# A change to a kernel

A Trainium2 kernel in raw Bass. Each change is traced through the code before it is run; then its result is given, and at the end why.

## The inputs

From the reference program:

~~~python
kernel_name = 'mk_adaln_d1_jaxref_r8_dc5eee'
_drawn_inputs = setup_inputs
def setup_inputs(seed: int=0):
    np.random.seed(seed)
    _w = jnp.asarray
    def _L0_attn_setup():
        import jax, jax.numpy as jnp
        import numpy as np
        B, S, H_DIM = (2, 256, 256)
        N_HEADS, D_HEAD = (16, 128)
        key = jax.random.key(seed)
        k1, k2, k3 = jax.random.split(key, 3)
        x = jax.random.normal(k1, (B, S, H_DIM), dtype=jnp.float32)
        w_qkv = jax.random.normal(k2, (H_DIM, 3 * N_HEADS * D_HEAD), dtype=jnp.float32) * 0.02
        w_o = jax.random.normal(k3, (N_HEADS * D_HEAD, H_DIM), dtype=jnp.float32) * 0.02
        return {'x': x, 'w_qkv': w_qkv, 'w_o': w_o}
    _L0_attn_in = _L0_attn_setup()
    def _L0_ffn_setup():
        import jax, jax.numpy as jnp
        import numpy as np
        B, L, D = (2, 128, 256)
        E, K = (8, 2)
        H, HS = (176, 352)
        key = jax.random.key(seed)
        ks = jax.random.split(key, 9)
        s = 0.02
        return {'x': jax.random.normal(ks[0], (B, L, D), dtype=jnp.float32), 'gate_w': jax.random.normal(ks[1], (E, D), dtype=jnp.float32) * s, 'w_gate': jax.random.normal(ks[2], (E, D, H), dtype=jnp.float32) * s, 'w_up': jax.random.normal(ks[3], (E, D, H), dtype=jnp.float32) * s, 'w_down': jax.random.normal(ks[4], (E, H, D), dtype=jnp.float32) * s, 'shgate_w': jax.random.normal(ks[5], (D,), dtype=jnp.float32) * s, 'shw_gate': jax.random.normal(ks[6], (D, HS), dtype=jnp.float32) * s, 'shw_up': jax.random.normal(ks[7], (D, HS), dtype=jnp.float32) * s, 'shw_down': jax.random.normal(ks[8], (HS, D), dtype=jnp.float32) * s}
    _L0_ffn_in = _L0_ffn_setup()
    _L0_c = _w((lambda *s: np.random.randn(*s).astype(np.float32) * 0.05)(8, 256))
    _L0_wmod = _w((lambda *s: np.random.randn(*s).astype(np.float32) * 0.05)(256, 6 * 256) * 256 ** (-0.5))
    _d = {'L0_attn_x': _L0_attn_in['x'], 'L0_attn_w_qkv': _L0_attn_in['w_qkv'], 'L0_attn_w_o': _L0_attn_in['w_o'], 'L0_ffn_gate_w': _L0_ffn_in['gate_w'], 'L0_ffn_w_gate': _L0_ffn_in['w_gate'], 'L0_ffn_w_up': _L0_ffn_in['w_up'], 'L0_ffn_w_down': _L0_ffn_in['w_down'], 'L0_ffn_shgate_w': _L0_ffn_in['shgate_w'], 'L0_ffn_shw_gate': _L0_ffn_in['shw_gate'], 'L0_ffn_shw_up': _L0_ffn_in['shw_up'], 'L0_ffn_shw_down': _L0_ffn_in['shw_down'], 'L0_c': _L0_c, 'L0_wmod': _L0_wmod}
    _x0 = _d['L0_attn_x']
    _d['L0_attn_x'] = jax.random.normal(jax.random.fold_in(jax.random.key(seed), 1), (8, 256, 256), dtype=_x0.dtype)
    del _x0
    return _d
def setup_inputs(seed=0):
    import zlib
    import numpy as np
    out = dict(_drawn_inputs(seed))
    spreads = {}
    factors = {'L0_ffn_gate_w': 8.0,
     'L0_ffn_w_gate': 8.0,
     'L0_ffn_w_up': 8.0,
     'L0_ffn_w_down': 8.0,
     'L0_ffn_shgate_w': 8.0,
     'L0_ffn_shw_gate': 8.0,
     'L0_ffn_shw_up': 8.0,
     'L0_ffn_shw_down': 8.0}
    for name, (base, spread) in spreads.items():
        noise = np.random.default_rng([zlib.crc32(name.encode()), seed]).standard_normal(out[name].shape)
        drawn = base * np.exp(spread * noise) if base else spread * noise
        out[name] = jnp.asarray(drawn.astype(out[name].dtype))
    for name, factor in factors.items():
        out[name] = (out[name] * factor).astype(out[name].dtype)
    return out
~~~

## The kernel

This version passes the check below. Parts that the changes do not touch are left out, as marked.

~~~python
from contextlib import ExitStack
import concourse.bass as bass
from concourse import mybir
P = 128
ALU = mybir.AluOpType
ACT = mybir.ActivationFunctionType
F32 = mybir.dt.float32
I32 = mybir.dt.int32
F32R = mybir.dt.float32r
AX_X = mybir.AxisListType.X
LN_EPS = 1e-5
NEWTON = 3
LN_LINKS = 5 + 3 * NEWTON
GATE_MIN = 0.25
SA, CA, GA, SB, CB, GB = range(6)
def adaln_block(nc, x, w_qkv, w_o, gate_w, w_gate, w_up, w_down, shgate_w, shw_gate, shw_up,
                shw_down, cond, wmod, ident_in, spread_in, order_in, out):
    B, S, D = x.shape
    HD = w_o.shape[0]
    DH = P
    NH = HD // DH
    DC = D // P
    TT = S // P
# ... lines 24 to 32 left out
    SCALE = float(DH) ** -0.5
    G = E + 1
    GP = G + G % 2
    UNITS = B * NH
# ... lines 37 to 40 left out
    with ctx:
# ... lines 42 to 47 left out
        mod = sb(keep, "mod", [P, 6, DC, B + 1])
        x1 = sb(keep, "x1", [P, B * TT, D])
        wraw = sb(keep, "wraw", [P, SLOTS, 4 * D])
        wq_hi = sb(early, "wq_hi", [P, NH, 3, DC, DH], F32R)
        wq_lo = sb(early, "wq_lo", [P, NH, 3, DC, DH], F32R)
        wo_hi = sb(early, "wo_hi", [P, NH, D], F32R)
        wo_lo = sb(early, "wo_lo", [P, NH, D], F32R)
        qk_hi = sb(early, "qk_hi", [P, 2, 2, S], F32R)
        qk_lo = sb(early, "qk_lo", [P, 2, 2, S], F32R)
        h_hi = sb(early, "h_hi", [P, DC, 2 * S], F32R)
        h_lo = sb(early, "h_lo", [P, DC, 2 * S], F32R)
        h_next = sb(early, "h_next", [P, DC, S])
        x_ln = sb(early, "x_ln", [P, TT, D])
        xn = sb(early, "xn", [P, TT, D])
        x_res = sb(early, "x_res", [P, TT, D])
        probs = sb(early, "probs", [P, 2, TT, S])
        psum_half = sb(early, "psum_half", [P, 2, S])
        psum = sb(early, "psum", [P, 2, S])
        psum_hi = sb(early, "psum_hi", [P, 2, S], F32R)
        psum_lo = sb(early, "psum_lo", [P, 2, S], F32R)
        ones = sb(early, "ones", [P, P], F32R)
        qsum = sb(early, "qsum", [P, 2, S])
        vals = sb(early, "vals", [P, 2, S])
        o_hi = sb(early, "o_hi", [P, 2, S], F32R)
        o_lo = sb(early, "o_lo", [P, 2, S], F32R)
        yT = sb(early, "yT", [P, DC, S])
        stats = sb(early, "stats", [P, TT, 6])
        mv = sb(early, "mv", [P, TT, 2])
        rstd = sb(early, "rstd", [P, TT])
        rtmp = sb(early, "rtmp", [P, TT])
        smax = sb(early, "smax", [P, 2, TT])
        nmax = sb(early, "nmax", [P, 2, TT])
        rsum = sb(early, "rsum", [P, 2, TT])
        rinv = sb(early, "rinv", [P, 2, TT])
        early.close()
        wmod_sb = x1[:].rearrange("p a b -> p (a b)")[:, 0:DC * 6 * D].rearrange("p (c n) -> p c n", c=DC)
        c_sb = wraw[0:B, SLOTS - 1, 0:D]
        cT = wraw[:, SLOTS - 1, D:D + DC * B].rearrange("p (c b) -> p c b", c=DC)
        cTs = wraw[:, SLOTS - 1, 2 * D:2 * D + DC * B].rearrange("p (c b) -> p c b", c=DC)
        mtmp = wraw[:, SLOTS - 1, 3 * D:3 * D + 2 * DC * B].rearrange("p (a c b) -> p a c b", a=2, c=DC)
# ... lines 88 to 97 left out
        h2_hi = sb(late, "h2_hi", [P, DC, B * S], F32R)
        h2_lo = sb(late, "h2_lo", [P, DC, B * S], F32R)
# ... lines 100 to 107 left out
        combT = sb(late, "combT", [2 * G, B * S], F32R)
# ... lines 109 to 139 left out
        bank = [ctx.enter_context(nc.psum_tensor(f"bank{i}", [P, 512], F32)) for i in range(8)]
        qk_ps = [bank[i][:].rearrange("p (a s) -> p a s", a=2) for i in (0, 1)]
        s_ps = [bank[i][:].rearrange("p (t s) -> p t s", t=TT) for i in (2, 3)]
        v_ps = [bank[i][:].rearrange("p (a s) -> p a s", a=2) for i in (4, 5)]
        acc = bank[6][:].rearrange("p (c s) -> p c s", c=DC)
        tr = bank[7][:].rearrange("p (c s) -> p c s", c=2)
# ... lines 146 to 152 left out
        mod_ready = sem("mod_ready")
        x_in = sem("x_in")
        xres_in = sem("xres_in")
        w_in = [sem(f"w_in{i}") for i in range(SLOTS)]
        w_hi_done = sem("w_hi_done")
        w_lo_done = sem("w_lo_done")
        ln_chain = sem("ln_chain")
        xn_done = sem("xn_done")
# ... lines 161 to 163 left out
        h_lo_done = sem("h_lo_done")
        qk_made = sem("qk_made")
        qk_hi_done = sem("qk_hi_done")
        qk_lo_done = sem("qk_lo_done")
        v_made = sem("v_made")
        s_made = sem("s_made")
        smax_done = sem("smax_done")
        nmax_done = sem("nmax_done")
        exp_done = sem("exp_done")
        rinv_done = sem("rinv_done")
        half_done = sem("half_done")
        psum_done = sem("psum_done")
        psum_hi_done = sem("psum_hi_done")
        psum_lo_done = sem("psum_lo_done")
        ones_done = sem("ones_done")
        qsum_done = sem("qsum_done")
        vals_done = sem("vals_done")
        o_hi_done = sem("o_hi_done")
        o_lo_done = sem("o_lo_done")
        wo_done = sem("wo_done")
        y_done = sem("y_done")
        y_tr = sem("y_tr")
        x1_done = sem("x1_done")
# ... lines 187 to 215 left out
        fu_done = sem("fu_done")
        fc_done = sem("fc_done")
        f_hi_done = sem("f_hi_done")
        f_lo_done = sem("f_lo_done")
        d_made = sem("d_made")
        y2_done = sem("y2_done")
        y2_tr = sem("y2_tr")
        x2_done = sem("x2_done")
        out_done = sem("out_done")
        def f32(ap):
            return ap.bitcast(F32)
        x_v = x.rearrange("b (t p) d -> b p t d", p=P)
        out_v = out.rearrange("b (t p) d -> p (b t) d", p=P)
# ... lines 229 to 235 stand in the diff
            sp.dma_start(ident[:], ident_in).then_inc(cst_in, 16)
            sp.dma_start(c_sb, cond).then_inc(cst_in, 16)
            wmod_v = wmod.rearrange("(c p) n -> p c n", p=P)
            sp.dma_start(wmod_sb[:, :, 0:2 * D], wmod_v[:, :, 0:2 * D]).then_inc(wmod_in[0], 16)
            sp.dma_start(x_ln[:], x_v[0]).then_inc(x_in, 16)
            def head_weights(h):
                if h >= SLOTS:
                    sp.wait_ge(w_lo_done, h - SLOTS + 1)
                if h == SLOTS - 1:
                    sp.wait_ge(mod_ready, 1)
                slot = wraw[:, h % SLOTS, :]
                dst = slot[:, 0:3 * D].rearrange("p (a c d) -> p a c d", a=3, c=DC)
                for a in range(3):
                    sp.dma_start(dst[:, a], wqkv_v[h][:, a]).then_inc(w_in[h % SLOTS], 16)
                sp.dma_start(slot[:, 3 * D:4 * D], wo_v[h]).then_inc(w_in[h % SLOTS], 16)
            head_weights(0)
            head_weights(1)
            sp.dma_start(wmod_sb[:, :, 2 * D:6 * D], wmod_v[:, :, 2 * D:6 * D]).then_inc(wmod_in[1], 16)
            sp.dma_start(x_res[:], x_v[0]).then_inc(xres_in, 16)
            for h in range(2, NH):
                head_weights(h)
                if h == SLOTS:
                    sp.wait_ge(xn_done, 1)
                    sp.dma_start(x_ln[:], x_v[1]).then_inc(x_in, 16)
            sp.wait_ge(w_lo_done, NH)
            sp.dma_start(draw[:, 0:FE, :], w_down.rearrange("e h d -> (e h) d").rearrange(
                "(j p) d -> p j d", p=P)).then_inc(dw_in, 16)
            full = HS // P
            sp.dma_start(draw[:, FE:FE + full, :], shw_down[0:full * P, :].rearrange(
                "(j p) d -> p j d", p=P)).then_inc(dw_in, 16)
            sp.dma_start(draw[0:HS - full * P, FE + full, :], shw_down[full * P:HS, :]).then_inc(dw_in, 16)
            with sp.Fori(1, B - 1) as b:
                sp.wait_ge(x1_done, b)
                sp.dma_start(x_res[:], x_v[b]).then_inc(xres_in, 16)
                sp.wait_ge(xn_done, b + 1)
                sp.dma_start(x_ln[:], x_v[b + 1]).then_inc(x_in, 16)
            sp.wait_ge(x1_done, B - 1)
            sp.dma_start(x_res[:], x_v[B - 1]).then_inc(xres_in, 16)
            sp.wait_ge(xn_done, B)
            sp.dma_start(x_ln[:], x_v[B - 1]).then_inc(x_in, 16)
            sp.wait_ge(qk_made, UNITS)
            sp.wait_ge(v_made, UNITS)
            for raw, w, shw in ((graw, w_gate, shw_gate), (uraw, w_up, shw_up)):
                for c in range(DC):
                    sp.dma_start(raw[:, c, 0:E * H].rearrange("p (e h) -> p e h", e=E),
                                 w[:, c * P:(c + 1) * P, :].rearrange("e p h -> p e h")).then_inc(fw_in, 16)
                sp.dma_start(raw[:, :, E * H:NF], shw.rearrange("(c p) h -> p c h", p=P)).then_inc(fw_in, 16)
            sp.wait_ge(x1_done, B)
            sp.dma_start(gw_sb[0:E, :], gate_w).then_inc(small_in, 16)
            sp.dma_start(gw_sb[E:G, :], shgate_w.rearrange("(a d) -> a d", a=1)).then_inc(small_in, 16)
            sp.dma_start(order, order_in.rearrange("p (t e) -> p t e", t=TPT)).then_inc(rank_in, 16)
            for q in range(0, FT * P, NT):
                n = min(NT, FT * P - q)
                if q:
                    sp.wait_ge(spread_done, q // NT)
                sp.dma_start(spread_raw[:, 0:n], spread_in[:, q:q + n]).then_inc(piece_in, 16)
            with sp.Fori(0, TILES) as t:
                sp.wait_ge(x2_done, t + 1)
                sp.dma_start(out_v[:, bass.ds(t * TPT, TPT), :], x2[:]).then_inc(out_done, 16)
            sp.wait_ge(out_done, 16 * TILES)
        @block.tensor
        def _(pe):
            def three(dst, lhs, rhs, start, stop, skip=False):
                n = len(lhs)
                for k in range(n):
                    for m, (i, j) in enumerate(((0, 0), (1, 0), (0, 1))):
                        mm = nc.tensor.matmul(dst, lhs[k][i], rhs[k][j], start=start and k == 0 and m == 0,
                                              stop=stop and k == n - 1 and m == 2, skip_group_check=skip)
                return mm
            pe.wait_ge(cst_in, 32)
            for c in range(DC):
                mm = nc.tensor.transpose(bank[0][:, c * B:(c + 1) * B], c_sb[:, c * P:(c + 1) * P], ident[0:B, 0:B])
            mm.then_inc(c_tr, 1)
            pe.wait_ge(c_silu, 1)
            mps = bank[1][:, 0:MODS * B].rearrange("p (m b) -> p m b", m=MODS)
            for part, (a, z) in enumerate(((0, 2 * DC), (2 * DC, MODS))):
                pe.wait_ge(wmod_in[part], 16)
                for m in range(a, z):
                    for c in range(DC):
                        mm = nc.tensor.matmul(mps[:, m, :] if part == 0 else bank[5][:, m * B:(m + 1) * B],
                                              wmod_sb[:, c, m * P:(m + 1) * P], cTs[:, c, :],
                                              start=c == 0, stop=c == DC - 1)
                mm.then_inc(mod_made, 1)
            def x_transposes(b):
                pe.wait_ge(xn_done, b + 1)
                if not isinstance(b, int) or b >= 2:
                    pe.wait_ge(x1_done, b - 1)
                for c in range(DC):
                    for t in range(TT):
                        mm = nc.tensor.transpose(tr[:, c, t * P:(t + 1) * P], xn[:, t, c * P:(c + 1) * P], ident[:])
                mm.then_inc(xn_tr, 1)
            def y_transposes(b):
                pe.wait_ge(y_done, b + 1)
                pe.wait_ge(hn_done, min(b + 2, B) if isinstance(b, int) else b + 2)
                for t in range(TT):
# ... lines 331 to 395 stand in the diff
                step(0, h)
            with pe.Fori(1, B) as b:
                for h in range(NH):
                    step(b, h)
            for h in range(STEP_YT + 1):
                step(B, h)
            tra, trb = (bank[i][:].rearrange("p (c s) -> p c s", c=2) for i in (5, 6))
            acc2 = [bank[3], bank[4]]
            pe.wait_ge(small_in, 32)
            pe.wait_ge(x1_done, B)
            for c in range(DC):
                mm = nc.tensor.transpose(bank[7][:, c * GP:c * GP + G], gw_sb[:, c * P:(c + 1) * P], ident[0:G, 0:G])
            mm.then_inc(gw_tr, 1)
            def rows_transposes(g):
# ... lines 410 to 412 left out
                for c in range(DC):
                    for t in range(TPT):
                        mm = nc.tensor.transpose((bank[5], bank[6])[c][:, t * P:(t + 1) * P],
                                                 xn2[:, t, c * P:(c + 1) * P], ident[:])
                mm.then_inc(xn2_tr, 1)
            def logits(g):
# ... lines 419 to 423 left out
                for t in range(TPT):
                    q = slice((g * TPT + t) * P, (g * TPT + t + 1) * P)
                    mm = three(bank[7][:, t * GP:(t + 1) * GP],
                               [(h2_hi[:, c, q], h2_lo[:, c, q]) for c in range(DC)],
                               [(gw_hi[:, c, :], gw_lo[:, c, :]) for c in range(DC)], True, True)
                mm.then_inc(lg_made, 1)
            def comb_transposes(g):
                pe.wait_ge(comb_done, g + 1)
                for t in range(TPT):
                    mm = nc.tensor.transpose(bank[7][0:2 * G, t * P:(t + 1) * P], comb2[:, t, :], ident[:])
                mm.then_inc(comb_tr, 1)
            def features(t, j, first):
                i = t * FT + j
                n = rows_of[j]
                f = slice(j * P, j * P + n)
                rhs = [(h2_hi[:, c, bass.ds(t * NT, NT)], h2_lo[:, c, bass.ds(t * NT, NT)]) for c in range(DC)]
# ... lines 440 to 445 left out
                three(bank[0][0:n, :], [(g_hi[:, c, f], g_lo[:, c, f]) for c in range(DC)], rhs,
# ... lines 447 to 453 left out
                three(bank[1][0:n, :], [(u_hi[:, c, f], u_lo[:, c, f]) for c in range(DC)], rhs,
                      True, True).then_inc(u_made, 1)
                nc.tensor.matmul(bank[2][0:n, :], spread[:, f], combT[:, bass.ds(t * NT, NT)],
                                 start=True, stop=True).then_inc(c_made, 1)
            def down(t, j, first, i):
# ... lines 459 to 462 left out
                if j == 0 and not (isinstance(t, int) and t == 0):
                    pe.wait_ge(y2_done, t)
                for c in range(DC):
                    q = slice(c * P, (c + 1) * P)
                    mm = three(acc2[c][:], [(d_hi[0:n, j, q], d_lo[0:n, j, q])],
                               [(f_hi[0:n, j % 2, :], f_lo[0:n, j % 2, :])], j == 0, j == FT - 1, skip=True)
                mm.then_inc(d_made, 1)
            def out_transposes(t):
                pe.wait_ge(y2_done, t + 1)
                if not (isinstance(t, int) and t == 0):
                    pe.wait_ge(x2_done, t)
                for k in range(TPT):
                    for c in range(DC):
                        mm = nc.tensor.transpose((tra, trb)[k // 2][:, k % 2, c * P:(c + 1) * P],
                                                 y2T[:, c, k * P:(k + 1) * P], ident[:])
                mm.then_inc(y2_tr, 1)
# ... lines 479 to 499 left out
                        down(t, j - 1, False, t * FT + j - 1)
                    if j == 2:
                        out_transposes(t - 1)
            down(TILES - 1, FT - 1, False, TILES * FT - 1)
            out_transposes(TILES - 1)
        @block.scalar
        def _(act):
            act.wait_ge(c_tr, 1)
            nc.scalar.activation(cTs, bank[0][:, 0:DC * B].rearrange("p (c b) -> p c b", c=DC),
                                 ACT.Silu).then_inc(c_silu, 1)
            def copy(dst, src):
                return nc.scalar.activation(dst, src, ACT.Copy)
            def split_head(h):
                act.wait_ge(w_in[h % SLOTS], 64 * (h // SLOTS + 1))
# ... lines 514 to 558 stand in the diff
            for h in range(NH):
                step(0, h)
# ... lines 561 to 567 stand in the diff
                if j == 0:
                    act.wait_ge(dw_in, 48)
                copy(d_hi[0:n, j, :], draw[0:n, j, :]).then_inc(d_hi_done, 1)
            def split_features(j):
                f = slice(j * P, j * P + rows_of[j])
                if j == 0:
                    act.wait_ge(fw_in, 96)
                copy(g_hi[:, :, f], graw[:, :, f])
                copy(u_hi[:, :, f], uraw[:, :, f]).then_inc(gu_hi_done, 1)
            def rows2_hi(g):
                act.wait_ge(h2_done, g + 1)
                copy(h2_hi[:, :, g * NT:(g + 1) * NT], h2[:]).then_inc(h2_hi_done, 1)
            def gates_exp(g):
                act.wait_ge(gate_sub, g + 1)
                nc.scalar.activation(pe_[:, :, 0:G], pe_[:, :, 0:G], ACT.Exp).then_inc(gate_exp, 1)
            def comb_out(g):
                act.wait_ge(comb_tr, g + 1)
                copy(combT[:, g * NT:(g + 1) * NT], bank[7][0:2 * G, 0:NT]).then_inc(combT_done, 1)
            def product_hi(i, j, first):
# ... lines 587 to 591 left out
                copy(f_hi[0:n, j % 2, :], fu[0:n, r, :]).then_inc(f_hi_done, 1)
# ... lines 593 to 598 left out
            act.wait_ge(x1_done, B)
            pieces = -(-FT * P // NT)
            for k in range(pieces):
                act.wait_ge(piece_in, 16 * (k + 1))
                q, n = k * NT, min(NT, FT * P - k * NT)
                copy(spread[:, q:q + n], spread_raw[:, 0:n]).then_inc(spread_done, 1)
# ... lines 605 to 633 left out
        def _(dve):
            def lo(dst, src, hi):
                return nc.vector.tensor_tensor(dst, src, f32(hi), ALU.subtract)
# ... lines 637 to 648 left out
            def deviation(link, v, y, t):
                ts, stt = nc.vector.tensor_scalar, nc.vector.scalar_tensor_tensor
                link(ts(v, v, LN_EPS, None, ALU.add))
                link(ts(t.bitcast(I32), v.bitcast(I32), 1, None, ALU.arith_shift_right))
                link(ts(y.bitcast(I32), t.bitcast(I32), -1.0, float(0x5F3759DF), ALU.mult, ALU.add))
                for _ in range(NEWTON):
                    link(stt(t, y, -0.5, y, ALU.mult, ALU.mult))
                    link(nc.vector.tensor_tensor(t, t, v, ALU.mult))
                    link(stt(y, t, 1.5, y, ALU.add, ALU.mult))
            link(mod_chain, nc.vector.memset(mod[:], 0.0))
            def gate(k, src):
                sgn, mag = mtmp[:, 0], mtmp[:, 1]
                link(mod_chain, nc.vector.tensor_scalar(sgn, src, 0.0, 2.0, ALU.is_ge, ALU.mult))
                link(mod_chain, nc.vector.tensor_scalar(sgn, sgn, -1.0, None, ALU.add))
                link(mod_chain, nc.vector.tensor_tensor(mag, sgn, src, ALU.mult))
                link(mod_chain, nc.vector.tensor_scalar(mag, mag, GATE_MIN, None, ALU.max))
                link(mod_chain, nc.vector.tensor_tensor(mod[:, k, :, 0:B], sgn, mag, ALU.mult))
            dve.wait_ge(c_tr, 1)
            def normalise(b):
                link = counted(ln_chain, LN_LINKS * b)
                dve.wait_ge(x_in, 16 * (b + 1))
                for t in range(TT):
                    st = nc.vector.bn_stats(stats[:, t, :], x_ln[:, t, :])
                link(st)
                nc.vector.memset(rtmp[:], 0.0)
                for t in range(TT):
# ... lines 675 to 677 left out
                if not isinstance(b, int) or b:
                    dve.wait_ge(xn_tr, b)
                for t in range(TT):
                    st = nc.vector.tensor_scalar(xn[:, t, :], x_ln[:, t, :], mv[:, t, 0:1], rstd[:, t:t + 1],
                                                 ALU.subtract, ALU.mult)
                st.then_inc(xn_done, 1)
            def modulate(b):
                dve.wait_ge(xn_tr, b + 1)
                q = bass.ds((b % 2) * S, S)
                for c in range(DC):
                    args = (tr[:, c, :], mod[:, CA, c, bass.ds(b, 1)], mod[:, SA, c, bass.ds(b, 1)])
                    nc.vector.tensor_scalar(h_next[:, c, :], *args, ALU.mult, ALU.add)
                    if c == 0 and (not isinstance(b, int) or b >= 2):
                        dve.wait_ge(v_made, (b - 1) * NH)
                    m = nc.vector.tensor_scalar(h_hi[:, c, q], *args, ALU.mult, ALU.add)
                m.then_inc(hn_done, 1)
                dve.wait_ge(hn_done, b + 1)
                lo(h_lo[:, :, q], h_next[:], h_hi[:, :, q]).then_inc(h_lo_done, 1)
            normalise(0)
            dve.wait_ge(mod_made, 1)
            mps = bank[1][:, 0:MODS * B].rearrange("p (k c b) -> p k c b", k=6, c=DC)
            link(mod_chain, nc.vector.tensor_copy(mod[:, SA, :, 0:B], mps[:, SA]))
            link(mod_chain, nc.vector.tensor_scalar(mod[:, CA, :, 0:B], mps[:, CA], 1.0, None, ALU.add))
            modulate(0)
            nc.vector.tensor_scalar(ones[:], ident[:], 0.0, 1.0, ALU.mult, ALU.add).then_inc(ones_done, 1)
            dve.wait_ge(mod_made, 2)
            mps2 = bank[5][:, 0:MODS * B].rearrange("p (k c b) -> p k c b", k=6, c=DC)
            link(mod_chain, nc.vector.tensor_copy(mod[:, SB, :, 0:B], mps2[:, SB]))
            link(mod_chain, nc.vector.tensor_scalar(mod[:, CB, :, 0:B], mps2[:, CB], 1.0, None, ALU.add))
# ... lines 707 to 766 stand in the diff
                for h in range(NH):
                    step(b, h)
            for h in range(STEP_X1 + 1):
                step(B, h)
            def normalise2(g):
                rows = x1[:, g * TPT:(g + 1) * TPT, :]
                for t in range(TPT):
                    st = nc.vector.bn_stats(stats2[:, t, :], rows[:, t, :])
                link(ln2_chain, st)
                for t in range(TPT):
                    st = nc.vector.bn_aggr(mv2[:, t, :], stats2[:, t, :])
                link(ln2_chain, st)
                deviation(lambda ins: link(ln2_chain, ins), mv2[:, :, 1], rstd2, rtmp2)
                if g:
                    dve.wait_ge(xn2_tr, g)
                for t in range(TPT):
                    st = nc.vector.tensor_scalar(xn2[:, t, :], rows[:, t, :], mv2[:, t, 0:1],
                                                 rstd2[:, t:t + 1], ALU.subtract, ALU.mult)
                st.then_inc(xn2_done, 1)
            def modulate2(g):
# ... lines 787 to 789 left out
                for c in range(DC):
                    for k in range(BPT):
                        b, q = g * BPT + k, slice(k * S, (k + 1) * S)
                        m = nc.vector.tensor_scalar(h2[:, c, q], bank[5 + c][:, q], mod[:, CB, c, b:b + 1],
                                                    mod[:, SB, c, b:b + 1], ALU.mult, ALU.add)
                m.then_inc(h2_done, 1)
                dve.wait_ge(h2_hi_done, g + 1)
                q = slice(g * NT, (g + 1) * NT)
                lo(h2_lo[:, :, q], h2[:], h2_hi[:, :, q]).then_inc(h2_lo_done, 1)
            def wide(ap, n=E):
                return ap.unsqueeze(2).to_broadcast([P, TPT, n])
            def expert_weights(g):
# ... lines 802 to 804 left out
                link(gate_chain, red(m1, logit[:, :, 0:E], AX_X, ALU.max))
                link(gate_chain, tt(pe_[:, :, 0:E], logit[:, :, 0:E], wide(m1), ALU.subtract))
                ts(pe_[:, :, E:G], logit[:, :, E:G], -1.0, None, ALU.mult).then_inc(gate_sub, 1)
                dve.wait_ge(gate_exp, g + 1)
                link(gate_chain, red(rr, pe_[:, :, 0:E], AX_X, ALU.add))
                link(gate_chain, nc.vector.reciprocal(rr, rr))
                link(gate_chain, tt(pr, pe_[:, :, 0:E], wide(rr), ALU.mult))
                def largest(src, m, sel):
                    link(gate_chain, red(m, src, AX_X, ALU.max))
                    link(gate_chain, tt(sel, src, wide(m), ALU.is_equal))
                    link(gate_chain, tt(sel, sel, order, ALU.mult))
                    link(gate_chain, red(kk, sel, AX_X, ALU.max))
# ... lines 817 to 820 left out
                link(gate_chain, nc.vector.scalar_tensor_tensor(tmp8, sel1, -2.0, pr, ALU.mult, ALU.add))
                largest(tmp8, m2, sel2)
                link(gate_chain, tt(rr, m1, m2, ALU.add))
                link(gate_chain, nc.vector.reciprocal(rr, rr))
                link(gate_chain, tt(sel1, sel1, sel2, ALU.add))
                link(gate_chain, tt(sel1, sel1, pr, ALU.mult))
                link(gate_chain, tt(comb[:, :, 0:E], sel1, wide(rr), ALU.mult))
                link(gate_chain, ts(m1, pe_[:, :, E], 1.0, None, ALU.add))
                link(gate_chain, nc.vector.reciprocal(comb[:, :, E], m1))
# ... lines 830 to 835 left out
            def product_lo(i, j):
# ... lines 837 to 839 left out
                lo(f_lo[0:n, j % 2, :], fu[0:n, r, :], f_hi[0:n, j % 2, :]).then_inc(f_lo_done, 1)
            def product(i, j, first):
# ... lines 842 to 847 left out
                nc.vector.tensor_tensor(fu[0:n, r, :], fs[0:n, :], bank[1][0:n, :], ALU.mult).then_inc(fu_done, 1)
                dve.wait_ge(fu_done, i + 1)
                dve.wait_ge(c_made, i + 1)
                nc.vector.tensor_tensor(fu[0:n, r, :], fu[0:n, r, :], bank[2][0:n, :], ALU.mult).then_inc(fc_done, 1)
            def scaled_output(t):
                dve.wait_ge(d_made, (t + 1) * FT)
                if not (isinstance(t, int) and t == 0):
                    dve.wait_ge(y2_tr, t)
                for c in range(DC):
                    for k in range(BPT):
                        q = slice(k * S, (k + 1) * S)
                        m = nc.vector.tensor_scalar(y2T[:, c, q], bank[3 + c][:, q],
                                                    mod[:, GB, c, bass.ds(BPT * t + k, 1)], None, ALU.mult)
                m.then_inc(y2_done, 1)
            def residual(t):
                dve.wait_ge(y2_tr, t + 1)
                if not (isinstance(t, int) and t == 0):
                    dve.wait_ge(out_done, 16 * t)
                for k in range(2):
                    src = bank[5 + k][:].rearrange("p (c s) -> p c s", c=2)
                    m = nc.vector.tensor_tensor(x2[:, 2 * k:2 * k + 2, :], x1[:, bass.ds(t * TPT + 2 * k, 2), :],
                                                src, ALU.add)
                m.then_inc(x2_done, 1)
            dve.wait_ge(x1_done, B)
# ... lines 872 to 877 left out
            lo(gw_lo[:], gwT, gw_hi[:]).then_inc(gw_done, 1)
# ... lines 879 to 907 left out
        def _(pool):
            def split_head(h):
                pool.wait_ge(w_hi_done, h + 1)
                raw = wraw[:, h % SLOTS, :]
                nc.gpsimd.tensor_tensor(wq_lo[:, h].rearrange("p a c d -> p (a c d)"), raw[:, 0:3 * D],
                                        f32(wq_hi[:, h].rearrange("p a c d -> p (a c d)")), ALU.subtract)
                nc.gpsimd.tensor_tensor(wo_lo[:, h, :], raw[:, 3 * D:4 * D], f32(wo_hi[:, h, :]),
                                        ALU.subtract).then_inc(w_lo_done, 1)
            def psum_lo_part(i, r):
                pool.wait_ge(psum_hi_done, i + 1)
                nc.gpsimd.tensor_tensor(psum_lo[:, r, :], psum[:, r, :], f32(psum_hi[:, r, :]),
                                        ALU.subtract).then_inc(psum_lo_done, 1)
            for h in range(3):
                split_head(h)
            for h in range(NH):
                if h + 3 < NH:
                    split_head(h + 3)
                psum_lo_part(h, h % 2)
            with pool.Fori(1, B) as b:
                for h in range(NH):
                    psum_lo_part(b * NH + h, h % 2)
            for j in range(FT):
                n = rows_of[j]
                f = slice(j * P, j * P + n)
# ... lines 932 to 963 left out
~~~

## The check

Each version is built for the chip and then run in the instruction-level simulator with its race detector on. The run must end, and the outputs must be finite and agree with the reference within bounds. A version can fail by a data race, a semaphore race, a deadlock, NaN or inf, wrong values, a read of memory that it has not written, or a refusal by the build. The simulator fills memory that was never written with NaN and refuses most reads of bytes that still belong to an earlier tile. The race detector takes semaphore waits and drains, with what follows from them, as order. Queue order serves between TensorE's matmuls and transposes, except in the row-tile case below; on another engine it does not order a compute instruction's write after an earlier compute instruction's read, whatever the distance. It also counts as data races, when nothing orders them, two engines on one PSUM bank and 32-partition quadrant, reads included; two matmuls from different row tiles of one tiling mode into one bank and quadrant; and two Pool instructions in which different Q7 cores both read or both write the same 16 partitions, the cores being counted from each operand's start partition. A wait on an engine's compute instruction covers its earlier compute instructions. Most reads of SBUF or PSUM bytes last written under another tensor's name are refused, padding included.

## Change 1, to the kernel above

~~~diff
--- before.py
+++ after.py
@@ -229,7 +229,16 @@
         wqkv_v = w_qkv.rearrange("(c p) (a h d) -> h p a c d", p=P, a=3, h=NH)
         wo_v = w_o.rearrange("(h p) n -> h p n", p=P)
         MODS = 6 * DC
-        STEP_Y, STEP_YT, STEP_X1, STEP_LN, STEP_XT, STEP_HN = 3, 5, 6, 7, 10, 11
+        LAG = dict(scores=1, smax=1, exp=2, qsum_p=3, v=4, qsum=5, vals=5, split=6, wo=7)
+        STEP_Y = LAG["wo"]
+        STEP_LN, STEP_YT, STEP_X1, STEP_XT, STEP_HN = STEP_Y + 1, STEP_Y + 2, STEP_Y + 3, STEP_Y + 4, STEP_Y + 5
+        def turn(b, h, lag, stage):
+            bb, g = (b, h - lag) if h >= lag else (b - 1, h - lag + NH)
+            if not isinstance(b, int) or (0 <= bb < B):
+                stage(bb, g, bb * NH + g)
+        def wait(eng, s, value):
+            if not isinstance(value, int) or value > 0:
+                eng.wait_ge(s, value)
         block = ctx.enter_context(nc.Block())
         @block.sync
         def _(sp):
@@ -331,65 +340,59 @@
                     for c in range(DC):
                         mm = nc.tensor.transpose(tr[:, t, c * P:(c + 1) * P], yT[:, c, t * P:(t + 1) * P], ident[:])
                 mm.then_inc(y_tr, 1)
+            def queries_keys(b, g, u):
+                if isinstance(b, int) and b == 0:
+                    pe.wait_ge(w_lo_done, g + 1)
+                if g == 0:
+                    pe.wait_ge(h_lo_done, b + 1)
+                wait(pe, qk_lo_done, u - 1)
+                for a in range(2):
+                    mm = three(qk_ps[g % 2][:, a, :],
+                               [(wq_hi[:, g, a, c, :], wq_lo[:, g, a, c, :]) for c in range(DC)],
+                               act_rows(b), True, True)
+                mm.then_inc(qk_made, 1)
+            def act_rows(b):
+                q = bass.ds((b % 2) * S, S)
+                return [(h_hi[:, c, q], h_lo[:, c, q]) for c in range(DC)]
+            def scores(b, g, u):
+                r = g % 2
+                pe.wait_ge(qk_lo_done, u + 1)
+                wait(pe, exp_done, u - 1)
+                for t in range(TT):
+                    q = slice(t * P, (t + 1) * P)
+                    mm = three(s_ps[r][:, t, :], [(qk_hi[:, r, 0, q], qk_lo[:, r, 0, q])],
+                               [(qk_hi[:, r, 1, :], qk_lo[:, r, 1, :])], True, True)
+                mm.then_inc(s_made, 1)
+            def values(b, g, u):
+                r = g % 2
+                if isinstance(b, int) and u == 0:
+                    pe.wait_ge(mod_ready, 1)
+                    pe.wait_ge(ones_done, 1)
+                wait(pe, vals_done, u - 1)
+                three(v_ps[r][:, 0, :], [(wq_hi[:, g, 2, c, :], wq_lo[:, g, 2, c, :]) for c in range(DC)],
+                      act_rows(b), True, True)
+                pe.wait_ge(psum_lo_done, u + 1)
+                nc.tensor.matmul(v_ps[r][:, 1, :], ones[:], psum_hi[:, r, :], start=True, stop=False)
+                nc.tensor.matmul(v_ps[r][:, 1, :], ones[:], psum_lo[:, r, :], start=False,
+                                 stop=True).then_inc(v_made, 1)
+            def project(b, g, u):
+                if g == 0:
+                    wait(pe, y_done, b)
+                pe.wait_ge(o_lo_done, u + 1)
+                for c in range(DC):
+                    f = slice(c * P, (c + 1) * P)
+                    mm = three(acc[:, c, :], [(wo_hi[:, g, f], wo_lo[:, g, f])],
+                               [(o_hi[:, g % 2, :], o_lo[:, g % 2, :])], g == 0 and c == 0,
+                               g == NH - 1 and c == DC - 1, skip=True)
+                mm.then_inc(wo_done, 1)
             def step(b, h):
-                i = b * NH + h
-                first = isinstance(b, int)
-                new = not first or i < UNITS
-                def has(lag):
-                    return not first or 0 <= i - lag < UNITS
-                def act_rows(lag):
-                    bb = b if h >= lag else b - 1
-                    q = bass.ds((bb % 2) * S, S)
-                    return [(h_hi[:, c, q], h_lo[:, c, q]) for c in range(DC)]
-                if new:
-                    if first:
-                        pe.wait_ge(w_lo_done, h + 1)
-                    if h == 0:
-                        pe.wait_ge(h_lo_done, b + 1)
-                    if not first or i >= 2:
-                        pe.wait_ge(qk_lo_done, i - 1)
-                    for a in range(2):
-                        mm = three(qk_ps[h % 2][:, a, :],
-                                   [(wq_hi[:, h, a, c, :], wq_lo[:, h, a, c, :]) for c in range(DC)],
-                                   act_rows(0), True, True)
-                    mm.then_inc(qk_made, 1)
-                if has(1):
-                    r = (h - 1) % 2
-                    pe.wait_ge(qk_lo_done, i)
-                    if not first or i >= 3:
-                        pe.wait_ge(exp_done, i - 2)
-                    for t in range(TT):
-                        q = slice(t * P, (t + 1) * P)
-                        mm = three(s_ps[r][:, t, :], [(qk_hi[:, r, 0, q], qk_lo[:, r, 0, q])],
-                                   [(qk_hi[:, r, 1, :], qk_lo[:, r, 1, :])], True, True)
-                    mm.then_inc(s_made, 1)
-                if has(3):
-                    g = (h - 3) % NH
-                    if g == 0 and (not first or b >= 1):
-                        pe.wait_ge(y_done, b)
-                    pe.wait_ge(o_lo_done, i - 2)
-                    for c in range(DC):
-                        f = slice(c * P, (c + 1) * P)
-                        mm = three(acc[:, c, :], [(wo_hi[:, g, f], wo_lo[:, g, f])],
-                                   [(o_hi[:, g % 2, :], o_lo[:, g % 2, :])], g == 0 and c == 0,
-                                   g == NH - 1 and c == DC - 1, skip=True)
-                    mm.then_inc(wo_done, 1)
-                if has(2):
-                    g, r = (h - 2) % NH, h % 2
-                    if not first or i >= 4:
-                        pe.wait_ge(vals_done, i - 3)
-                    if first and i == 2:
-                        pe.wait_ge(mod_ready, 1)
-                        pe.wait_ge(ones_done, 1)
-                    three(v_ps[r][:, 0, :], [(wq_hi[:, g, 2, c, :], wq_lo[:, g, 2, c, :]) for c in range(DC)],
-                          act_rows(2), True, True)
-                    pe.wait_ge(psum_lo_done, i - 1)
-                    nc.tensor.matmul(v_ps[r][:, 1, :], ones[:], psum_hi[:, r, :], start=True, stop=False)
-                    nc.tensor.matmul(v_ps[r][:, 1, :], ones[:], psum_lo[:, r, :], start=False,
-                                     stop=True).then_inc(v_made, 1)
-                if new and h == STEP_XT:
+                turn(b, h, 0, queries_keys)
+                turn(b, h, LAG["scores"], scores)
+                turn(b, h, LAG["wo"], project)
+                turn(b, h, LAG["v"], values)
+                if h == STEP_XT and not (isinstance(b, int) and b == B):
                     x_transposes(b + 1)
-                if (not first or b >= 1) and h == STEP_YT:
+                if h == STEP_YT and not (isinstance(b, int) and b == 0):
                     y_transposes(b - 1)
             x_transposes(0)
             for h in range(NH):
@@ -514,45 +517,39 @@
                 raw = wraw[:, h % SLOTS, :]
                 copy(wq_hi[:, h].rearrange("p a c d -> p (a c d)"), raw[:, 0:3 * D])
                 copy(wo_hi[:, h, :], raw[:, 3 * D:4 * D]).then_inc(w_hi_done, 1)
+            def split_qk(b, g, u):
+                act.wait_ge(qk_made, u + 1)
+                wait(act, s_made, u - 1)
+                copy(qk_hi[:, g % 2], qk_ps[g % 2]).then_inc(qk_hi_done, 1)
+            def exponentials(b, g, u):
+                r = g % 2
+                wait(act, psum_done, u - 1)
+                act.wait_ge(nmax_done, u + 1)
+                for t in range(TT):
+                    e = nc.scalar.activation(probs[:, r, t, :], s_ps[r][:, t, :], ACT.Exp,
+                                             bias=nmax[:, r, t:t + 1], scale=SCALE,
+                                             accum_out=rsum[:, r, t:t + 1])
+                e.then_inc(exp_done, 1)
+            def split_psum(b, g, u):
+                wait(act, v_made, u - 1)
+                act.wait_ge(psum_done, u + 1)
+                copy(psum_hi[:, g % 2, :], psum[:, g % 2, :]).then_inc(psum_hi_done, 1)
+            def query_sums(b, g, u):
+                wait(act, vals_done, u - 1)
+                act.wait_ge(v_made, u + 1)
+                copy(qsum[:, g % 2, :], v_ps[g % 2][:, 1, :]).then_inc(qsum_done, 1)
+            def split_values(b, g, u):
+                wait(act, wo_done, u - 1)
+                act.wait_ge(vals_done, u + 1)
+                copy(o_hi[:, g % 2, :], vals[:, g % 2, :]).then_inc(o_hi_done, 1)
             def step(b, h):
-                i = b * NH + h
-                first = isinstance(b, int)
-                new = not first or i < UNITS
-                r3 = (h - 3) % 2
-                def has(lag):
-                    return not first or 0 <= i - lag < UNITS
-                if first and b == 0 and h + 3 < NH:
+                if isinstance(b, int) and b == 0 and h + 3 < NH:
                     split_head(h + 3)
-                if has(3):
-                    if not first or i >= 5:
-                        act.wait_ge(vals_done, i - 4)
-                    act.wait_ge(v_made, i - 2)
-                    copy(qsum[:, r3, :], v_ps[r3][:, 1, :]).then_inc(qsum_done, 1)
-                if new:
-                    act.wait_ge(qk_made, i + 1)
-                    if not first or i >= 2:
-                        act.wait_ge(s_made, i - 1)
-                    copy(qk_hi[:, h % 2], qk_ps[h % 2]).then_inc(qk_hi_done, 1)
-                if has(1):
-                    r = (h - 1) % 2
-                    if not first or i >= 3:
-                        act.wait_ge(psum_done, i - 2)
-                    act.wait_ge(nmax_done, i)
-                    for t in range(TT):
-                        e = nc.scalar.activation(probs[:, r, t, :], s_ps[r][:, t, :], ACT.Exp,
-                                                 bias=nmax[:, r, t:t + 1], scale=SCALE,
-                                                 accum_out=rsum[:, r, t:t + 1])
-                    e.then_inc(exp_done, 1)
-                if has(3):
-                    act.wait_ge(vals_done, i - 2)
-                    if not first or i >= 5:
-                        act.wait_ge(wo_done, i - 4)
-                    copy(o_hi[:, r3 % 2, :], vals[:, r3 % 2, :]).then_inc(o_hi_done, 1)
-                if has(1):
-                    act.wait_ge(psum_done, i)
-                    if not first or i >= 3:
-                        act.wait_ge(v_made, i - 2)
-                    copy(psum_hi[:, r, :], psum[:, r, :]).then_inc(psum_hi_done, 1)
+                turn(b, h, LAG["qsum"], query_sums)
+                turn(b, h, LAG["split"], split_values)
+                turn(b, h, LAG["exp"], exponentials)
+                turn(b, h, 0, split_qk)
+                turn(b, h, LAG["qsum_p"], split_psum)
             split_head(0)
             split_head(1)
             split_head(2)
@@ -561,7 +558,7 @@
             with act.Fori(1, B) as b:
                 for h in range(NH):
                     step(b, h)
-            for h in range(3):
+            for h in range(LAG["wo"]):
                 step(B, h)
             def split_down(j):
                 n = rows_of[j]
@@ -707,60 +704,68 @@
             gate(GA, mps2[:, GA])
             gate(GB, mps2[:, GB])
             nc.vector.memset(mtmp[:, 0, 0, 0:1], 0.0).then_inc(mod_ready, 1)
+            def split_qk(b, g, u):
+                dve.wait_ge(qk_hi_done, u + 1)
+                lo(qk_lo[:, g % 2], qk_ps[g % 2], qk_hi[:, g % 2]).then_inc(qk_lo_done, 1)
+            def row_max(b, g, u):
+                r = g % 2
+                dve.wait_ge(s_made, u + 1)
+                nc.vector.tensor_reduce(smax[:, r, :], s_ps[r], AX_X, ALU.max).then_inc(smax_done, 1)
+                dve.wait_ge(smax_done, u + 1)
+                nc.vector.tensor_scalar(nmax[:, r, :], smax[:, r, :], -SCALE, None, ALU.mult).then_inc(nmax_done, 1)
+            def row_inverse(b, g, u):
+                dve.wait_ge(exp_done, u + 1)
+                nc.vector.reciprocal(rinv[:, g % 2, :], rsum[:, g % 2, :]).then_inc(rinv_done, 1)
+            def half_sum(b, g, u):
+                r = g % 2
+                dve.wait_ge(rinv_done, u + 1)
+                nc.vector.tensor_scalar(psum_half[:, r, :], probs[:, r, 0, :], rinv[:, r, 0:1], None,
+                                        ALU.mult).then_inc(half_done, 1)
+            def full_sum(b, g, u):
+                r = g % 2
+                wait(dve, psum_lo_done, u - 1)
+                dve.wait_ge(half_done, u + 1)
+                nc.vector.scalar_tensor_tensor(psum[:, r, :], probs[:, r, 1, :], rinv[:, r, 1:2],
+                                               psum_half[:, r, :], ALU.mult, ALU.add).then_inc(psum_done, 1)
+            def times_v(b, g, u):
+                r = g % 2
+                wait(dve, o_lo_done, u - 1)
+                dve.wait_ge(qsum_done, u + 1)
+                nc.vector.tensor_tensor(vals[:, r, :], v_ps[r][:, 0, :], qsum[:, r, :],
+                                        ALU.mult).then_inc(vals_done, 1)
+            def split_values(b, g, u):
+                r = g % 2
+                dve.wait_ge(o_hi_done, u + 1)
+                lo(o_lo[:, r, :], vals[:, r, :], o_hi[:, r, :]).then_inc(o_lo_done, 1)
+            def gated_output(b):
+                dve.wait_ge(wo_done, (b + 1) * NH)
+                wait(dve, y_tr, b)
+                for c in range(DC):
+                    m = nc.vector.tensor_scalar(yT[:, c, :], acc[:, c, :], mod[:, GA, c, bass.ds(b, 1)],
+                                                None, ALU.mult)
+                m.then_inc(y_done, 1)
+            def residual1(b):
+                dve.wait_ge(y_tr, b + 1)
+                dve.wait_ge(xres_in, 16 * (b + 1))
+                nc.vector.tensor_tensor(x1[:, bass.ds(TT * b, TT), :], x_res[:], tr, ALU.add).then_inc(x1_done, 1)
             def step(b, h):
-                i = b * NH + h
-                first = isinstance(b, int)
-                new = not first or i < UNITS
-                def has(lag):
-                    return not first or 0 <= i - lag < UNITS
-                if new:
-                    dve.wait_ge(qk_hi_done, i + 1)
-                    lo(qk_lo[:, h % 2], qk_ps[h % 2], qk_hi[:, h % 2]).then_inc(qk_lo_done, 1)
-                r = (h - 1) % 2
-                if has(1):
-                    dve.wait_ge(s_made, i)
-                    nc.vector.tensor_reduce(smax[:, r, :], s_ps[r], AX_X, ALU.max).then_inc(smax_done, 1)
-                    dve.wait_ge(smax_done, i)
-                    nc.vector.tensor_scalar(nmax[:, r, :], smax[:, r, :], -SCALE, None,
-                                            ALU.mult).then_inc(nmax_done, 1)
-                if has(3):
-                    r3 = (h - 3) % 2
-                    if not first or i >= 5:
-                        dve.wait_ge(o_lo_done, i - 4)
-                    dve.wait_ge(qsum_done, i - 2)
-                    nc.vector.tensor_tensor(vals[:, r3, :], v_ps[r3][:, 0, :], qsum[:, r3, :],
-                                            ALU.mult).then_inc(vals_done, 1)
-                if (not first or b >= 1) and h == STEP_Y:
-                    dve.wait_ge(wo_done, b * NH)
-                    if not first or b >= 2:
-                        dve.wait_ge(y_tr, b - 1)
-                    for c in range(DC):
-                        m = nc.vector.tensor_scalar(yT[:, c, :], acc[:, c, :], mod[:, GA, c, bass.ds(b - 1, 1)],
-                                                    None, ALU.mult)
-                    m.then_inc(y_done, 1)
-                if (not first or b >= 1) and h == STEP_X1:
-                    dve.wait_ge(y_tr, b)
-                    dve.wait_ge(xres_in, 16 * b)
-                    nc.vector.tensor_tensor(x1[:, bass.ds(TT * (b - 1), TT), :], x_res[:], tr,
-                                            ALU.add).then_inc(x1_done, 1)
-                if new and h == STEP_LN:
+                last = isinstance(b, int) and b == B
+                some = not (isinstance(b, int) and b == 0)
+                if some and h == STEP_Y:
+                    gated_output(b - 1)
+                turn(b, h, LAG["qsum_p"], row_inverse)
+                turn(b, h, LAG["vals"], times_v)
+                turn(b, h, LAG["qsum_p"], half_sum)
+                turn(b, h, LAG["split"], split_values)
+                turn(b, h, LAG["qsum_p"], full_sum)
+                turn(b, h, LAG["smax"], row_max)
+                turn(b, h, 0, split_qk)
+                if some and h == STEP_X1:
+                    residual1(b - 1)
+                if not last and h == STEP_LN:
                     normalise(b + 1)
-                if new and h == STEP_HN:
+                if not last and h == STEP_HN:
                     modulate(b + 1)
-                if has(1):
-                    dve.wait_ge(exp_done, i)
-                    nc.vector.reciprocal(rinv[:, r, :], rsum[:, r, :]).then_inc(rinv_done, 1)
-                    dve.wait_ge(rinv_done, i)
-                    nc.vector.tensor_scalar(psum_half[:, r, :], probs[:, r, 0, :], rinv[:, r, 0:1], None,
-                                            ALU.mult).then_inc(half_done, 1)
-                    if not first or i >= 3:
-                        dve.wait_ge(psum_lo_done, i - 2)
-                    dve.wait_ge(half_done, i)
-                    nc.vector.scalar_tensor_tensor(psum[:, r, :], probs[:, r, 1, :], rinv[:, r, 1:2],
-                                                   psum_half[:, r, :], ALU.mult, ALU.add).then_inc(psum_done, 1)
-                if has(3):
-                    dve.wait_ge(o_hi_done, i - 2)
-                    lo(o_lo[:, r3, :], vals[:, r3, :], o_hi[:, r3, :]).then_inc(o_lo_done, 1)
             for h in range(NH):
                 step(0, h)
             with dve.Fori(1, B) as b:
~~~

### Trace

1. The hunks, in order.
   - Constants: the STEP numbers are replaced by `LAG` (scores 1, smax 1, exp 2, qsum_p 3, v 4, qsum 5, vals 5, split 6, wo 7). `STEP_Y` = 7, `STEP_LN` = 8, `STEP_YT` = 9, `STEP_X1` = 10, `STEP_XT` = 11, `STEP_HN` = 12. `turn` and `wait` helpers are added.
   - TensorE: the step becomes queries_keys (banks 0, 1), scores (banks 2, 3), project (bank 6), values (banks 4, 5), then the bank 7 transposes at h = 11 and h = 9.
   - ScalarE: five stages on qsum, o_hi, probs/rsum, qk_hi and psum_hi. The drain is `range(LAG["wo"])`, 7 steps.
   - VectorE: stages on rinv, vals, psum_half, o_lo, psum, smax/nmax and qk_lo. `gated_output` comes first in step 7, then `normalise` at 8, `residual1` at 10 and `modulate` at 12.
   - The sync queue and the Pool queue have no hunk.

2. Helper arithmetic. NH is 16 (w_o has 2048 rows, DH is 128) and B is 8. At integer b = 0, h = 3, lag 4, `turn` gives bb = -1 and skips the stage. At b = B with h < lag it gives bb = 7, g = h - lag + 16. At h >= lag it gives bb = 8 and skips. Inside the loop, b runs 1 to 7 as a register, and b = 1, h = 0, lag 7 gives bb = 0, g = 9, u = 9. The longest stage drain is project, h = 0..6. TensorE runs 10 drain steps, VectorE 11 and ScalarE 7, so every stage finishes.

3. Do the two-slot buffers survive the longer lags? Each reuse of a slot by unit u needs the readers of u - 2.
   - `wait(pe, qk_lo_done, u - 1)` covers qk_lo of unit u - 2, and qk_hi's bank read came before it through `qk_hi_done`.
   - `split_qk` on ScalarE waits `s_made` u - 1, so scores of u - 2 have read qk_hi and qk_lo.
   - `scores` waits `exp_done` u - 1; exp of u - 2 followed `nmax_done`, so row_max's bank read is also past.
   - `exponentials` waits `psum_done` u - 1. That follows `half_done` and `rinv_done` of u - 2, so probs and rsum are free.
   - rinv and psum_half on VectorE are rewritten after `exp_done` u + 1, whose exp already waited for `psum_done` of u - 2. The same-engine write after read is therefore ordered by semaphore.

4. The second half of the chain.
   - `full_sum` waits `psum_lo_done` u - 1, and Pool's psum_lo followed `psum_hi_done`.
   - `split_psum` waits `v_made` u - 1, and values of u - 2 had waited psum_lo of u - 2.
   - `values` waits `vals_done` u - 1; the bank's other reader, `query_sums`, is ordered before vals by `qsum_done`.
   - `times_v` waits `o_lo_done` u - 1, and `split_values` on ScalarE waits `wo_done` u - 1.
   
   No bank among 0 to 5 has two engines on it unordered. Bank 5 also held modulation results, and unit 0's `pe.wait_ge(mod_ready, 1)` stands before any write of banks 4 or 5.

5. Can the stage loop itself lock? At global step i, VectorE's vals(i-5) needs ScalarE's qsum(i-5), the first instruction group of ScalarE step i. That needs values(i-5), at TensorE step i-1, which needs psum_lo(i-5), from ScalarE and VectorE step i-2. o_lo(i-6) needs o_hi(i-6) at ScalarE step i, which needs vals(i-6) from VectorE step i-1. row_max(i-1) needs scores(i-1) at TensorE step i, needing qk_lo(i-1) from step i-1. qk_lo(i) needs qk_hi(i), which stands after exp(i-2), needing nmax(i-2) from step i-1. psum_hi(i-3) needs full_sum(i-3), earlier in VectorE step i than qk_lo. Every edge goes back in step or stands earlier in the same step, so the stages run.

6. Batch-end events on TensorE and VectorE. Unit (b-1, 15) is projected at step (b, 6). `gated_output(b - 1)` opens VectorE step (b, 7), and project of (b, 0) on TensorE step (b, 7) waits `y_done` b, which this supplies. `y_transposes(b - 1)` at (b, 9) waits `hn_done` b + 1, from modulate(b) at (b-1, 12). `residual1(b - 1)` at (b, 10) waits `y_tr` b. `x_transposes(b + 1)` at (b, 11) waits `x1_done` b and `xn_done` b + 2. `modulate(b + 1)` at (b, 12) waits `v_made` b·16; values of (b-1, 15) are at TensorE step (b, 3). Bank 7 passes in turn between its users.

7. The new order has normalise (8) before residual1 (10), where the old had STEP_X1 = 6 before STEP_LN = 7. Who feeds normalise? `dve.wait_ge(x_in, 16 * (b + 1))`, with x_ln loaded by the sync queue. Its loads: `x_v[0]` gives 16, `x_v[1]` after `xn_done` 1 gives 32, and then the loop:
   `sp.wait_ge(x1_done, b)`, load x_res, `sp.wait_ge(xn_done, b + 1)`, load x_ln of b + 1.
   
   Batch b = 0: normalise(1) at step (0, 8) needs x_in 32. That load waits only for `xn_done` 1, so it is met.
   
   Batch b = 1: normalise(2) at step (1, 8) needs x_in 48. The only third load is in the sync loop's trip b = 1, behind `sp.wait_ge(x1_done, 1)`. The first increment of `x1_done` is `residual1(0)`, at VectorE step (1, 10).

8. Could anything else raise either semaphore? `x1_done` is incremented in the printed code only by residual1, and `x_in` only by the sync queue's x_ln loads. The dummy load of `x_v[B - 1]` comes after the loop, further behind. VectorE's queue stands at the x_in wait inside step (1, 8) and cannot reach step (1, 10), as VectorE's queue is strict FIFO (the Trainium skill, PSUM page). The sync queue waits at `x1_done` ≥ 1 with x_in at 32. The two wait on each other for ever, on every schedule.

9. Does something fail before that point? Before step (1, 8) the accesses are those of steps 3 to 6, all ordered. The first batch's sync code waits on `w_lo_done` and `mod_ready`, and VectorE finishes `mod_ready` before its step (0, 0). The new instructions keep the operands and shapes of the removed ones, so the build has no new operand to refuse. GPSIMD gains nothing.

10. Weighing: the slot reuse and bank sharing close. The cycle between `sp.wait_ge(x1_done, b)` and `normalise(b + 1)` placed ahead of `residual1(b - 1)` is certain from b = 1. The forecast is a deadlock, with VectorE waiting for x_in 48 and the sync queue for x1_done 1.

Verdict before the run: it deadlocks (chance of passing: 3 in 100).

### Result

The version deadlocked.

~~~text
DeadlockException: Deadlock detected!
simulate(): machine quiescent with 9 timeline(s) still parked — deadlock:
  Core 0: DVE waits for SP, SP waits for DVE.
  The program has branches, so an instruction said to be still to come may never run.
  Core 0: DVE is stuck at I-3989 (BNStats, kernel.py:668): x_in (Sem109) is 32 and must be >= 48. SP I-159 (DMACopy, kernel.py:280) would add 16, but comes 4 instructions after I-5328, where SP is stuck; 1 more instruction would add to it.
  Core 0: SP is stuck at I-5328 (FusedRegOps, just before kernel.py:278): x1_done (Sem144) is 0 and must be >= 1. DVE I-4097 (TensorTensor, kernel.py:750) would add 1, but comes 58 instructions after I-3989, where DVE is stuck; 1 more instruction would add to it.
  Core 0: PL is stuck at I-5203 (TensorTensor, kernel.py:923): psum_hi_done (Sem134) is 22 and must be >= 23. ACT I-2801 (Activation, kernel.py:514) adds 1 on each pass of its loop, and ACT is stuck in that loop at I-2965; 18 more instructions would add to it.
  Core 0: ACT is stuck at I-2965 (Activation, kernel.py:514): psum_done (Sem133) is 22 and must be >= 23. DVE I-3789 (TensorScalarPtr, kernel.py:728) adds 1 on each pass of its loop, and DVE is stuck in that loop at I-3989; 18 more instructions would add to it.
~~~

## Trying a fix

Steps 7 and 8 found this cycle: DVE's x_in 32 of 48 is `normalise(2)`, SP's x1_done 0 of 1 is the loop's first wait. Loading `x_ln` before waiting for `x1_done` cuts it. The dummy load behind `x1_done` B - 1 needs the same, or `normalise(8)` sticks.

~~~diff
--- before.py
+++ after.py
@@ -275,12 +275,12 @@
             sp.dma_start(draw[0:HS - full * P, FE + full, :], shw_down[full * P:HS, :]).then_inc(dw_in, 16)
             with sp.Fori(1, B - 1) as b:
+                sp.wait_ge(xn_done, b + 1)
+                sp.dma_start(x_ln[:], x_v[b + 1]).then_inc(x_in, 16)
                 sp.wait_ge(x1_done, b)
                 sp.dma_start(x_res[:], x_v[b]).then_inc(xres_in, 16)
-                sp.wait_ge(xn_done, b + 1)
-                sp.dma_start(x_ln[:], x_v[b + 1]).then_inc(x_in, 16)
+            sp.wait_ge(xn_done, B)
+            sp.dma_start(x_ln[:], x_v[B - 1]).then_inc(x_in, 16)
             sp.wait_ge(x1_done, B - 1)
             sp.dma_start(x_res[:], x_v[B - 1]).then_inc(xres_in, 16)
-            sp.wait_ge(xn_done, B)
-            sp.dma_start(x_ln[:], x_v[B - 1]).then_inc(x_in, 16)
             sp.wait_ge(qk_made, UNITS)
             sp.wait_ge(v_made, UNITS)
~~~

The load for `normalise(b + 1)` now needs only `xn_done` b + 1, from step (b - 1, 8), and the previous trip's `x1_done` b - 1, from step (b - 1, 10). Both precede step (b, 8). Totals stay 144 for x_in and 128 for xres_in, and each buffer keeps its guard. The remaining risk is a fault past batch 1, above all where left-out late tensors reuse early bytes during the longer drain; the printed waits look sufficient. Chance of passing: 87 in 100.

The patched version passed the check.

The run bears out that moving both pairs breaks the cycle. That `normalise(8)` needs the second move is read from the code, as the first move was not run alone. The try rested on left-out lines for the late tensors; the check found no fault in them, but they cannot be followed in the printed code. The run was not made on a chip. The patch cures the fault and keeps the new step numbers. `x_res` still waits for `x1_done`; the added wait is met earlier. "needs only" is false for trip 1: `sp.wait_ge(w_lo_done, NH)` also stands ahead. Giving `normalise` step 10, behind `residual1`, is another place, not run.

## Why change 1 failed

A queue's wait holds back everything behind it, so a load must not stand behind a semaphore that its own consumer's queue raises only later. The rule comes from code and message. Before the change, `STEP_X1` 6 ahead of `STEP_LN` 7 matched the sync queue's order. A chip would hang as well (not run): the Trainium skill's page on debugging hangs lists unsatisfiable semaphore waits as a cause.

The trace in hindsight. Steps 7 and 8 decided it. One statement in step 7 is false: "That load waits only for `xn_done` 1". The load of `x_v[1]` follows `head_weights(h)` at `h == SLOTS` on the same queue, which first waits `w_lo_done` 1; `mod_ready` 1 was waited for at `h == SLOTS - 1`. Both waits are met, so the result stands. Step 5 calls qsum the first instruction group of a ScalarE step; in batch 0, while h + 3 < 16, `split_head(h + 3)` stands before it. Its list leaves out the `split_head` edges, though they also point backwards. The first result settles that the run reached batch 1; the patched version settles, for the simulator, the slot reuse of steps 3 and 4.

To carry over. When a change reorders two stages on one engine, check every other queue that feeds both: if its loads are issued in the old order behind waits on those stages, run the first loop trip by hand with semaphore values, and then the last.
